# A change to a kernel

A Trainium2 kernel in Tile. Each change is traced through the code before it is run; then its result is given, and at the end why.

## The inputs

From the reference program:

~~~python
kernel_name = 'mk_prb_d4_jaxref_r8_2ae51d'
~~~

The reference program's inputs, by name, type and shape:

~~~text
L0_attn_x: float32 [16, 256, 128]
L0_attn_log_A: float32 [128, 64]
L0_attn_B_param: float32 [128, 64]
L0_attn_C_param: float32 [128, 64]
L0_attn_D_param: float32 [128]
L0_attn_log_dt: float32 [128]
L0_attn_ln_gamma: float32 [128]
L0_attn_ln_beta: float32 [128]
L0_attn_W_out: float32 [128, 128]
L0_attn_b_out: float32 [128]
L0_ffn_ln_scale: float32 [128]
L0_ffn_ln_bias: float32 [128]
L0_ffn_gate_w: float32 [8, 128]
L0_ffn_Wg: float32 [8, 128, 256]
L0_ffn_Wu: float32 [8, 128, 256]
L0_ffn_Wd: float32 [8, 256, 128]
L0_ffn_sWg: float32 [128, 256]
L0_ffn_sWu: float32 [128, 256]
L0_ffn_sWd: float32 [256, 128]
L1_attn_Wq: float32 [128, 128]
L1_attn_Wk: float32 [128, 128]
L1_attn_Wv: float32 [128, 128]
L1_attn_Wo: float32 [128, 128]
L1_attn_bo: float32 [128]
L1_ffn_w_gate: int32 [384, 128]
L1_ffn_w_up: int32 [384, 128]
L1_ffn_w_down: int32 [128, 384]
L2_attn_Wq: float32 [128, 128]
L2_attn_bq: float32 [128]
L2_attn_Wk: float32 [128, 128]
L2_attn_bk: float32 [128]
L2_attn_Wv: float32 [128, 128]
L2_attn_bv: float32 [128]
L2_attn_Wo: float32 [128, 128]
L2_attn_bo: float32 [128]
L2_ffn_w1_w: float32 [512, 128]
L2_ffn_w1_s: float32 [512]
L2_ffn_w2_w: float32 [512, 128]
L2_ffn_w2_s: float32 [512]
L2_ffn_h1_w: float32 [512, 512]
L2_ffn_h1_s: float32 [512]
L2_ffn_h2_w: float32 [512, 512]
L2_ffn_h2_s: float32 [512]
L2_ffn_w3_w: float32 [128, 512]
L2_ffn_w3_s: float32 [128]
L3_attn_Wq: float32 [128, 128]
L3_attn_Wk: float32 [128, 128]
L3_attn_Wv: float32 [128, 128]
L3_attn_Wo: float32 [128, 128]
L3_ffn_cn_w1: float32 [128, 128]
L3_ffn_cn_b1: float32 [128]
L3_ffn_cn_w2: float32 [128, 64]
L3_ffn_cn_b2: float32 [64]
L3_ffn_cn_w3: float32 [64, 32]
L3_ffn_cn_b3: float32 [32]
L3_ffn_cn_w4: float32 [32, 1]
L3_ffn_cn_b4: float32 [1]
L3_ffn_gc_w1: float32 [128, 64]
L3_ffn_gc_b1: float32 [64]
L3_ffn_gc_w2: float32 [64, 32]
L3_ffn_gc_b2: float32 [32]
L3_ffn_gc_w3: float32 [32, 1]
L3_ffn_gc_b3: float32 [1]
L3_ffn_adaptive_range: float32 [1]
~~~

## The kernel

This version passes the check below. Parts that the changes do not touch are left out, as marked.

~~~python
from contextlib import ExitStack, contextmanager
import numpy as np
import concourse.bass as bass
import concourse.tile as tile
from concourse import mybir
from concourse._compat import with_exitstack
F32 = mybir.dt.float32
BF16 = mybir.dt.bfloat16
I32 = mybir.dt.int32
AF = mybir.ActivationFunctionType
ALU = mybir.AluOpType
AX = mybir.AxisListType
PSUM = bass.MemoryType.PSUM
DRAM = bass.MemoryType.DRAM
P = 128
B, S, D = 16, 256, 128
NBLK = 8
NT = 4
E = 8
EPS = 1e-5
ISQ = float(1.0 / np.sqrt(8.0))
NEG = -1e30
HALVES = (range(0, 4), range(4, 8))
SLOTS = 256
TILES = B * S // SLOTS + E - 1
CONST = dict(ident=128, bones=128, twist=128, hmask=2, hone=2, pick=128, after=64, before=64)
CONST0 = dict(fine=16, coarse=16, rank=8, upper=128, fills=8, lower=64, tileno=TILES, rowno=1)
PK0 = dict(log_a=64, bpar=64, cpar=64, log_dt=64, dpar=32, lns=1, lnb=1, gate=8, gamma=1, beta=1, wout=128, bout=128)
PK1 = dict(wq=256, wk=256, wv=128, wo=128)
# ... lines 30 to 36 stand in the diff
    for name, n in spec.items():
        out[name] = slice(at, at + n)
        at += n
    return out, at
@with_exitstack
def program(ctx: ExitStack, tc: tile.TileContext, x, consts, consts0, rows, pk0, w0s, w0e, pk1, pk1i, pk2, pk3, out):
    nc = tc.nc
    cp = ctx.enter_context(tc.tile_pool(name="keep", bufs=1))
    dp = ctx.enter_context(tc.tile_pool(name="dram", bufs=1, space=DRAM))
    psum = {}
    def bank(name):
        return psum["now"].tile([P, 512], F32, tag="ps", name=name)
# ... lines 49 to 51 left out
    def banks(singles, pairs):
        with ExitStack() as st:
            tag = f"{len(psum)}_{singles}"
            psum["now"] = st.enter_context(
                tc.tile_pool(name=f"ps{tag}", bufs=singles, space=PSUM, reuse_waits="tile")
            )
            if pairs:
                psum["pairs"] = st.enter_context(
                    tc.tile_pool(name=f"pp{tag}", bufs=pairs, space=PSUM, reuse_waits="tile")
                )
            psum[tag] = True
            yield
    order = mybir.DependencyInfo(mybir.DependencyClass.NoSync, mybir.DependencyReason.DATA)
    def load(pool, src, spec, name, dt=F32, eng=None, behind=None):
# ... lines 66 to 68 left out
        if behind:
            tc.add_manual_dep(d.ins, behind.ins.name, order, reason="not ahead of it")
        return {k: t[:, s] for k, s in cols.items()}
    X = [cp.tile([P, NT, D], F32, tag=f"x{i}", name=f"x{i}") for i in range(NBLK)]
    xv = x.rearrange("(i n p) d -> i p n d", p=P, n=NT)
    ov = out.rearrange("(i n p) d -> i p n d", p=P, n=NT)
    xin = [nc.sync.dma_start(out=X[0], in_=xv[0])]
    early = ctx.enter_context(ExitStack())
    wp = early.enter_context(tc.tile_pool(name="l0w", bufs=1))
    W0 = load(wp, pk0, PK0, "pk0", eng=nc.scalar)
    W0.update(load(wp, consts0, CONST0, "consts0", eng=nc.scalar))
    C = load(cp, consts, CONST, "consts", eng=nc.scalar)
    for i in range(1, NBLK):
        xin.append(nc.sync.dma_start(out=X[i], in_=xv[i]))
    row = cp.tile([P, 2, D], F32, tag="row", name="row")
    ident = C["ident"]
# ... lines 85 to 87 left out
    xT = [cp.tile([P, 512], F32, tag=f"xT{i}", name=f"xT{i}") for i in range(NBLK)]
    def mm(o, l, r, start=True, stop=True):
        nc.tensor.matmul(o, l, r, start=start, stop=stop)
    def inv_std(pool, mv, n, name):
        v = pool.tile([P, n], F32, tag="rvar", name=f"v_{name}")
        r = pool.tile([P, n], F32, tag="rstd", name=name)
        nc.gpsimd.tensor_tensor(v, mv[:, :, 1], power[:, 0:n], ALU.add)
        nc.gpsimd.tensor_tensor(r, v, power[:, 16 : 16 + n], ALU.pow)
        return r
# ... lines 97 to 101 left out
        for _ in range(3):
# ... lines 103 to 106 left out
    def stats(pool, src, mv, name):
        st = pool.tile([P, NT, 6], F32, tag="bst", name=name)
        for t in range(NT):
            nc.vector.bn_stats(st[:, t, :], src[:, t, :])
            nc.vector.bn_aggr(mv[:, t, :], st[:, t, :])
    def normalise(dst, src, mv, r, at):
        for t in range(NT):
            nc.vector.tensor_scalar(
                dst[:, t, :], src[:, t, :], mv[:, at + t, 0:1], r[:, at + t : at + t + 1],
                ALU.subtract, ALU.mult,
            )
    def transpose4(src, name):
        ps = bank(name)
        for t in range(NT):
            nc.tensor.transpose(ps[:, t * P : (t + 1) * P], src[:, t, :], ident)
        return ps
    negm = []
    for n in range(2):
        t = cp.tile([P, 4, 2, 4, 2, 16], F32, tag=f"negm{n}", name=f"negm{n}")
        nc.gpsimd.memset(t, 0.0)
        negm.append(t)
    vals = []
    for n in range(2):
        t = cp.tile([P, 8, 8, 2, 16], F32, tag=f"vals{n}", name=f"vals{n}")
        nc.gpsimd.memset(t, 0.0)
        for j in range(2):
            nc.gpsimd.memset(t[64 * j : 64 * j + 64, :, :, j, 8:9], 1.0)
        vals.append(t)
    pick, after, before = (cp.tile([P, n], BF16, tag=k, name=k) for k, n in (("pick", 128), ("after", 64), ("before", 64)))
    def norm_steps(pool, blocks, layer, into=None):
        n = len(blocks) * NT
# ... lines 138 to 145 stand in the diff
            yield
            ps = transpose4(t, f"xnT{layer}_{i}")
            nc.scalar.copy(xT[i], ps)
            yield
    with early, banks(8, 0), tc.tile_pool(name="l0", bufs=2) as sp:
        shared = wp.tile([P, 6, 128], F32, tag="shared", name="shared")
        nc.sync.dma_start(out=shared.rearrange("p a b -> p (a b)"), in_=w0s)
        nc.sync.dma_start(out=row, in_=rows)
        W1 = load(cp, pk1, PK1, "pk1", eng=nc.sync)
        ones2 = wp.tile([P, P], F32, tag="ones2", name="ones2")
        nc.vector.memset(ones2, 1.0)
        sync = mybir.DependencyInfo(mybir.DependencyClass.Sync, mybir.DependencyReason.DATA)
        Z = wp.tile([P, 3, B, D], F32, tag="Z", name="Z")
# ... lines 159 to 161 left out
        for hf in range(2):
            XS.append(dp.tile([TILES * SLOTS, D], F32, tag=f"XS{hf}", name=f"XS{hf}"))
            YS.append(dp.tile([TILES * SLOTS, D], F32, tag=f"YS{hf}", name=f"YS{hf}"))
            flat = XS[hf].rearrange("(p n) d -> p n d", p=P)
            n = TILES * SLOTS // P
            fills.append([(flat[:, k : min(k + B, n), :], zero[:, 0 : min(B, n - k), :]) for k in range(0, n, B)])
        HN = NBLK // 2 * NT
        N = NBLK * NT
        scatters = [[], []]
        xn = [wp.tile([P, NT, D], F32, tag=f"xn{i}", name=f"xn{i}") for i in range(NBLK)]
        small = lambda name, hf, *shape: sp.tile([P, *shape], F32, tag=name, name=f"{name}_{hf}")
        V = nc.vector
        mvs, lgs = {}, {}
        def clear(hf):
            for o, i in fills[hf]:
                zeroed[hf].append(nc.sync.dma_start(out=o, in_=i))
        def spread(hf, ns):
            if hf not in mvs:
                mvs[hf] = small("mv0", hf, HN, 2)
            for n in ns:
                stats(sp, X[HALVES[hf][n]], mvs[hf][:, n * NT : (n + 1) * NT, :], f"st0_{hf}{n}")
        def scales(hf):
            mv = mvs[hf]
            v = small("rv0", hf, 2, HN)
            V.tensor_scalar(v[:, 0], mv[:, :, 1], EPS, None, ALU.add)
# ... lines 187 to 197 left out
        def plain(hf, n, by_act):
            i = HALVES[hf][n]
            mv, r, _, off, _, _ = mvs[hf]
# ... lines 201 to 234 left out
        slots = cp.tile([P, 2, 2, HN], I32, tag="slots", name="slots")
        top = [cp.tile([P, N], F32, tag=f"m{k}", name=f"m{k}") for k in range(2)]
        rows_of = wp.tile([P, 2, TILES], I32, tag="rows", name="rows")
        def route(hf):
# ... lines 239 to 241 left out
            wide = lambda a: a.unsqueeze(2).to_broadcast([P, HN, E])
# ... lines 243 to 295 left out
            base = full("base")
# ... lines 297 to 318 left out
        def scatter(hf, n, k):
# ... lines 320 to 325 left out
            for z in zeroed[hf]:
                tc.add_manual_dep(d.ins, z.ins.name, sync, reason="zeros before slots")
# ... lines 328 to 427 left out
        def again(i):
            return wp.tile([P, NT, D], F32, tag=f"xn{i}", name=f"xn1_{i}")
        def shared_expert(i):
# ... lines 431 to 441 left out
            xf = X[i].rearrange("p t d -> p (t d)")
            nc.vector.tensor_tensor(xf, xf, py, ALU.add)
        jobs = [(hf, j) for hf in range(2) for j in range(TILES)]
        live, experts = {}, {}
# ... lines 446 to 468 left out
        def turn_slots(k):
# ... lines 470 to 473 left out
            v["xT"] = sp.tile([P, SLOTS], F32, tag="xsT", name=f"xsT{k}", bufs=3)
# ... lines 475 to 509 left out
        def mixed(i):
            po = bank(f"po0_{i}")
            for t in range(NT):
                mm(po[:, t * P : (t + 1) * P], yT[:, t % 2, 2 * i + t // 2, :], mix, t == 0, t == NT - 1)
            xf = X[i].rearrange("p t d -> p (t d)")
# ... lines 515 to 522 left out
        with tc.manual_schedule(engines=ordered):
# ... lines 524 to 569 left out
        with tc.manual_schedule(engines=ordered):
# ... lines 571 to 589 left out
        with tc.manual_schedule(engines=ordered):
# ... lines 591 to 605 left out
        with tc.manual_schedule(engines=ordered | {mybir.EngineType.Pool}):
# ... lines 607 to 613 left out
            for k in range(NJ):
# ... lines 615 to 629 left out
                if 0 <= n < 12:
                    combine(0, n)
                    if n == 7:
                        norms.append(norm_steps(sp, (0, 1), 1, again))
                    if n == 11:
                        norms.append(norm_steps(sp, (2,), 1, again))
                if norms and next(norms[0], True):
                    norms.pop(0)
            for f in norms:
                for _ in f:
                    pass
        for k, t in (("pick", pick), ("after", after), ("before", before)):
            nc.vector.tensor_copy(t, C[k])
        left = [(0, n) for n in range(12, HN)] + [(1, n) for n in range(HN)]
        for hn in left[:6]:
            fetch_outputs(*hn)
        def rest():
            waiting = left[6:]
            for k in range(0, len(left), 2):
                for hn in left[k : k + 2]:
                    combine(*hn)
                    if waiting:
                        fetch_outputs(*waiting.pop(0))
                yield
                done = left[k + 1]
                if done[1] % NT == NT - 1:
                    yield from norm_steps(fp, (HALVES[done[0]][done[1] // NT],), 1)
    lp = ctx.enter_context(tc.tile_pool(name="late", bufs=1))
    W3 = load(lp, pk3, PK3, "pk3", eng=nc.sync, behind=stored)
    fp = ctx.enter_context(tc.tile_pool(name="work", bufs=2))
    until2 = ctx.enter_context(ExitStack())
    W2 = load(until2.enter_context(tc.tile_pool(name="late2", bufs=1)), pk2, PK2, "pk2", eng=nc.sync, behind=stored)
    def norm_half(blocks, layer, keep=None):
        mv = fp.tile([P, 4 * NT, 2], F32, tag="mv", name=f"mv{layer}_{blocks[0]}")
        for n, i in enumerate(blocks):
            stats(fp, X[i], mv[:, n * NT : (n + 1) * NT, :], f"st{layer}_{i}")
        r = inv_std(fp, mv, 4 * NT, f"r{layer}_{blocks[0]}")
        made = {}
        for n, i in enumerate(blocks):
            t = (keep or fp).tile([P, NT, D], F32, tag=f"xn{i}" if keep else "xn", name=f"xn{layer}_{i}")
            made[i] = t
            normalise(t, X[i], mv, r, n * NT)
# ... lines 672 to 678 stand in the diff
        def project(i):
            name = f"{layer}_{i}"
            t = blk[i] = dict(cx=ap_.tile([P, NT, D], F32, tag="cx", name=f"cx_{name}", bufs=3))
            for k in ("Qp", "Kp"):
                t[k] = ap_.tile([P, 2, 512], F32, tag=k, name=f"{k}_{name}")
            for k in ("Qm", "Km"):
                t[k] = ap_.tile([P, 2, 8, 2, 64], F32, tag=k, name=f"{k}_{name}")
            for T in range(2):
                ps = bank(f"pq{T}_{name}")
                mm(ps, w["wq"][:, T * P : (T + 1) * P], xT[i])
                nc.scalar.copy(t["Qp"][:, T, :], ps)
                for j in range(2):
                    nc.scalar.activation(t["Qm"][:, T, :, j, :], chunks(ps), AF.Copy, scale=C["hmask"][:, j : j + 1])
                yield
            for T in range(2):
                ps = bank(f"pk{T}_{name}")
                mm(ps, w["wk"][:, T * P : (T + 1) * P], xT[i])
                nc.scalar.copy(t["Kp"][:, T, :], ps)
                for j in range(2):
                    nc.vector.tensor_scalar(
                        t["Km"][:, T, :, j, :], chunks(t["Kp"][:, T, :]), C["hmask"][:, j : j + 1],
                        C["hone"][:, j : j + 1], ALU.mult, ALU.add,
                    )
                yield
            ps = bank(f"pv_{name}")
            for c in range(8):
                for j in range(2):
                    mm(
                        ps[64 * j : 64 * j + 64, c * 64 : (c + 1) * 64],
                        xT[i][:, c * 64 : (c + 1) * 64], w["wv"][:, 64 * j : 64 * j + 64],
                    )
            for j in range(2):
                r = slice(64 * j, 64 * j + 64)
                nc.scalar.copy(vals[i % 2][r, :, :, j, 0:8], ps[r].rearrange("p (c h k) -> p c h k", c=8, h=8))
            yield
        def score(tiles, lhs, rhs, parts, wide, cut, mask):
            for T in range(2):
                for c, at, k0, k1 in parts:
                    for g in range(4):
                        r = slice(32 * g, 32 * g + 32)
# ... lines 719 to 733 left out
        def maxima(i, bl, step):
# ... lines 735 to 744 left out
            wide = 128 if step == 2 else 256
# ... lines 746 to 778 left out
        def weights(i, bl, step):
# ... lines 780 to 786 left out
            wide = 128 if step == 2 else 256
            E = t["E", bl, step] = ap_.tile([P, 4, 2 * wide], F32, tag=f"E{step}", name=f"E{step}_{name}", bufs=1)
# ... lines 789 to 792 left out
            for n in range(2):
                nc.scalar.activation(E[:, 2 * n : 2 * n + 2, :], se[n][:, :, 0 : 2 * wide], AF.Exp, scale=ISQ)
                if late:
                    for _, at in parts:
                        d = E.rearrange("p g (t q) -> p g t q", t=2)[:, 2 * n : 2 * n + 2, :, at : at + 64]
                        for j in range(2):
                            r = slice(64 * j, 64 * j + 64)
                            nc.gpsimd.affine_select(
                                out=d[r], in_=d[r], pattern=[[0, 2], [0, 2], [1, 64]], compare_op=ALU.is_ge, fill=0.0,
                                base=0, channel_multiplier=-1,
                            )
        def context(i, bl):
            t, name = blk[i], f"{layer}_{i}_{bl}"
            ps = bank(f"av_{name}")
            for n, (c, step, at, wide) in enumerate(((0, 0, 0, 256), (1, 1, 64, 256), (3, 1, 0, 256), (2, 2, 0, 128))):
                nq = 256 - 64 * c
                for T in range(2):
                    for g in range(4):
                        mm(
                            ps[32 * g : 32 * g + 32, (T + 1) * S - nq : (T + 1) * S],
                            vals[i % 2][:, 4 * bl + c, 4 * T + g].rearrange("p j k -> p (j k)"),
                            t["E", bl, step][:, g, T * wide + at : T * wide + at + nq], n == 0 and T == 0, n == 3 and T == 1,
                        )
            cu = t["cu", bl] = ap_.tile([P, 2, S], F32, tag="cu", name=f"cu_{name}")
            nc.scalar.copy(cu, ps.rearrange("p (t q) -> p t q", t=2))
        def divide(i, bl):
            t, name = blk[i], f"{layer}_{i}_{bl}"
            ps = bank(f"cu_{name}")
            for c in range(2):
                for T in range(2):
                    nc.tensor.transpose(
                        ps[:, (2 * c + T) * P : (2 * c + T + 1) * P], t["cu", bl][:, T, c * P : (c + 1) * P], ident
                    )
            p3 = ps.rearrange("p (h k) -> p h k", k=16)
            rd = ap_.tile([P, 32, 1], F32, tag="rd", name=f"rd_{name}")
            nc.vector.reciprocal(rd, p3[:, :, 8:9])
            nc.vector.tensor_tensor(
                t["cx"][:, 2 * bl : 2 * bl + 2, :].rearrange("p c (h k) -> p (c h) k", k=8), p3[:, :, 0:8],
                rd.to_broadcast([P, 32, 8]), ALU.mult,
            )
        def turn(i):
            name = f"{layer}_{i}"
            ps = transpose4(blk[i]["cx"], f"cxT_{name}")
            cT[i] = kp_.tile([P, 512], F32, tag="cT", name=f"cT_{name}", bufs=keep)
            nc.scalar.copy(cT[i], ps)
        seqs = [(i, bl) for i in blocks for bl in range(2)]
# ... lines 839 to 844 stand in the diff
                now, last, old = (seqs[k] if 0 <= k < len(seqs) else None for k in (s, s - 1, s - 2))
                if now and now[1] == 0 and now[0] != blocks[-1]:
                    coming = project(blocks[blocks.index(now[0]) + 1])
                for step in range(3):
                    if now:
# ... lines 850 to 855 stand in the diff
                        if turns:
                            turn(turns.pop())
                    elif step > 0:
                        next(coming, None)
                    if dense:
                        dense(s, 2 * step, cT)
                    if last:
                        weights(*last, step)
                    if old and step == (1 if late else 0):
                        divide(*old)
                        if old[1] == 1:
                            turns.append(old[0])
                    if step == 0:
                        next(coming, None)
                    if dense:
                        dense(s, 2 * step + 1, cT)
                if now:
                    shift(*now)
                if s < 3:
                    next(beside, None)
                if dense:
                    dense(s, 6, cT)
            for i in turns:
                turn(i)
            if dense:
                dense(len(seqs) + 2, 6, cT)
        return cT
    with tc.tile_pool(name="l1w", bufs=1) as wp:
        I1 = load(wp, pk1i, PK1I, "pk1i", dt=I32)
# ... lines 885 to 890 left out
        def gate(i, c):
            ps = bank(f"g1_{i}_{c}")
            mm(ps, F1["gate"][:, c * P : (c + 1) * P], xT[i])
            t = hs[i, c] = wp.tile([P, 512], F32, tag="h", name=f"h1_{i}_{c}", bufs=4)
            nc.scalar.activation(t, ps, AF.Tanh, scale=0.5)
            hs[i, c] = (t, ps)
        def up(i, c):
            t, g = hs[i, c]
            nc.vector.scalar_tensor_tensor(t, t, 1.0, g, ALU.add, ALU.mult)
            ps = bank(f"u1_{i}_{c}")
            mm(ps, F1["up"][:, c * P : (c + 1) * P], xT[i])
            nc.vector.tensor_tensor(t, t, ps, ALU.mult)
            hs[i, c] = t
        def down(i, cT):
            po = bank(f"po1_{i}")
            for t in range(NT):
                ot, ts_ = po[:, t * P : (t + 1) * P], slice(t * P, (t + 1) * P)
                for c in range(3):
                    mm(ot, hs[i, c][:, ts_], F1["down"][:, c * P : (c + 1) * P], c == 0, False)
                mm(ot, cT[i][:, ts_], W1["wo"], False, True)
            xf = X[i].rearrange("p t d -> p (t d)")
            nc.vector.tensor_tensor(xf, xf, po, ALU.add)
            nc.vector.tensor_tensor(X[i], X[i], row[:, 0].unsqueeze(1).to_broadcast([P, NT, D]), ALU.add)
        def dense(s, gap, cT):
            i, odd = s // 2 - 1, s % 2
            if s == 2 and gap == 0:
                whole()
            if 0 <= i < NBLK and (gap, odd) in ((2, 0), (2, 1)):
                gate(i, odd)
            if 0 <= i < NBLK and (gap, odd) in ((3, 0), (3, 1)):
                up(i, odd)
                if odd:
                    gate(i, 2)
            if 0 <= i < NBLK and (gap, odd) == (6, 1):
                up(i, 2)
            if (gap, odd) == (6, 0) and i >= 1:
# ... lines 927 to 939 stand in the diff
            w3, W2["w3"].rearrange("p (c o) -> p c o", c=4), W2["s3"].unsqueeze(1).to_broadcast([P, 4, 128]), ALU.mult
        )
        def window(i):
            qkv = []
            for n in ("q", "k", "v"):
                ps = bank(f"p{n}2_{i}")
                mm(ps, W2["w" + n], xT[i])
                t = sp.tile([P, 2, S], F32, tag=n + "2", name=f"{n}2_{i}")
                nc.scalar.activation(t.rearrange("p b s -> p (b s)"), ps, AF.Identity, bias=W2["b" + n])
                qkv.append(t)
            yield
            q, k, v = qkv
            sc = []
            for j in range(3):
                pr = sp.tile([P, 2, S], F32, tag="pr2", name=f"pr2_{i}_{j}", bufs=3)
                nc.gpsimd.tensor_tensor(pr[:, :, j:], q[:, :, j:], k[:, :, 0 : S - j], ALU.mult)
                ps = bank(f"s2_{i}_{j}").rearrange("p (b s) -> p b s", b=2)
                for b in range(2):
                    mm(ps[:, b, j:], C["bones"], pr[:, b, j:])
                sc.append(ps)
            m = sp.tile([P, 2, S], F32, tag="m2", name=f"m2_{i}")
# ... lines 961 to 963 left out
            den = sp.tile([P, 2, S], F32, tag="den2", name=f"den2_{i}")
            y = sp.tile([P, 2, S], F32, tag="y2", name=f"y2_{i}")
            for j in range(3):
                e = den if j == 0 else sp.tile([P, 2, S], F32, tag="e2", name=f"e2_{i}_{j}")
                nc.vector.tensor_tensor(e[:, :, j:], sc[j][:, :, j:], m[:, :, j:], ALU.subtract)
                nc.scalar.activation(e[:, :, j:], e[:, :, j:], AF.Exp, scale=ISQ)
                if j == 0:
                    nc.gpsimd.tensor_tensor(y, e, v, ALU.mult)
                else:
                    ev = sp.tile([P, 2, S], F32, tag="ev2", name=f"ev2_{i}_{j}")
                    nc.gpsimd.tensor_tensor(ev[:, :, j:], e[:, :, j:], v[:, :, 0 : S - j], ALU.mult)
                    nc.vector.tensor_tensor(y[:, :, j:], y[:, :, j:], ev[:, :, j:], ALU.add)
                    nc.vector.tensor_tensor(den[:, :, j:], den[:, :, j:], e[:, :, j:], ALU.add)
            nc.vector.reciprocal(den, den)
# ... lines 978 to 992 stand in the diff
                    mm(pb, W2["w2"][:, c * P : (c + 1) * P], xT[i])
                    nc.scalar.activation(h0[:, c, :], pa, AF.Silu, scale=W2["s1"][:, c : c + 1])
                    nc.vector.scalar_tensor_tensor(
                        h0[:, c, :], pb, W2["s2"][:, c : c + 1], h0[:, c, :], ALU.mult, ALU.mult
                    )
                yT = next(steps)
                prev = h0
# ... lines 1000 to 1011 stand in the diff
                nc.vector.tensor_tensor(X[i], X[i], row[:, 1].unsqueeze(1).to_broadcast([P, NT, D]), ALU.add)
                for t in range(NT):
                    ot, ts_ = po[:, t * P : (t + 1) * P], slice(t * P, (t + 1) * P)
                    mm(ot, yT[:, ts_], W2["wo"], True, False)
                    for c in range(4):
                        mm(ot, prev[:, c, ts_], w3[:, c, :], False, c == 3)
# ... lines 1018 to 1211 stand in the diff
    for name, a in parts.items():
        a = np.asarray(a)
        out[: a.shape[0], cols[name]] = a
    return out
def constants():
    i = np.arange(P)
    twist = np.zeros((P, P), np.float32)
    for to, of, sign in ((0, 64, 1), (32, 96, -1), (64, 0, -1), (96, 32, 1)):
        twist[of + np.arange(32), to + np.arange(32)] = sign
    slot, odd = i % 16, (i // 16) % 2
    own = odd[:, None] == np.arange(2)[None, :]
    return pack(CONST, dict(
        ident=np.eye(P),
        bones=(i[:, None] // 8 == i[None, :] // 8),
        twist=twist,
# ... lines 1227 to 1229 left out
        after=np.where(np.arange(64)[None, :] > (i % 64)[:, None], NEG, 0.0),
        before=np.where(np.arange(64)[None, :] < (i % 64)[:, None], NEG, 0.0),
    )), pack(CONST0, dict(
        fine=np.broadcast_to(15 - np.arange(16), (P, 16)),
        coarse=np.broadcast_to(240 - 16 * np.arange(16), (P, 16)),
        rank=np.broadcast_to(8 - np.arange(8), (P, 8)),
        upper=i[:, None] < i[None, :],
        fills=np.broadcast_to(SLOTS * np.arange(8), (P, 8)),
        lower=np.broadcast_to((np.arange(E)[None, :] < np.arange(E)[:, None]).reshape(1, -1), (P, E * E)),
        tileno=np.broadcast_to(np.arange(TILES), (P, TILES)),
        rowno=i[:, None],
    ))
def per_partition(v, rows=P):
    return np.asarray(v).reshape(-1, rows).T
def across(v, n=P):
    v = np.asarray(v).reshape(1, -1)
    return np.broadcast_to(v, (n, v.shape[1]))
def chunked(w):
    w = np.asarray(w)
    return w.reshape(-1, P, w.shape[1]).transpose(1, 0, 2).reshape(P, -1)
def paired(w):
    return np.asarray(w).reshape(P, 8, 2, 8).transpose(0, 2, 1, 3).reshape(P, 128)
def states(a):
    return np.asarray(a).reshape(2, 64, 64).transpose(0, 2, 1).reshape(P, 64)
def direct(d):
    out = np.zeros((4, 32, 2, 16), np.float32)
    out[:, 15] = np.asarray(d).reshape(2, 16, 4).transpose(2, 0, 1)
    return out.reshape(P, 32)
def headed(w):
# ... lines 1259 to 1269 stand in the diff
    a1 = {k[8:]: a for k, a in v.items() if k.startswith("L1_attn_")}
    f1 = {k[7:]: a for k, a in v.items() if k.startswith("L1_ffn_")}
    a2 = {k[8:]: a for k, a in v.items() if k.startswith("L2_attn_")}
    f2 = {k[7:]: a for k, a in v.items() if k.startswith("L2_ffn_")}
    a3 = {k[8:]: a for k, a in v.items() if k.startswith("L3_attn_")}
    f3 = {k[7:]: a for k, a in v.items() if k.startswith("L3_ffn_")}
    ex = np.zeros((P, E + 1, 6, 128), np.float32)
    for e in range(E + 1):
        g, u, d = (f0["sWg"], f0["sWu"], f0["sWd"]) if e == 0 else (f0["Wg"][e - 1], f0["Wu"][e - 1], f0["Wd"][e - 1])
        ex[:, e, 0:2] = np.asarray(g).reshape(P, 2, 128)
        ex[:, e, 2:4] = np.asarray(u).reshape(P, 2, 128)
        ex[:, e, 4:6] = np.asarray(d).reshape(2, P, 128).transpose(1, 0, 2)
    rows = np.stack([across(b) for b in (a1["bo"], a2["bo"])], 1)
    col = lambda b: np.asarray(b).reshape(-1, 1)
    consts, consts0 = constants()
    return {
        "x": np.asarray(a0["x"]).reshape(B * S, D),
# ... lines 1287 to 1289 left out
        "pk0": pack(PK0, dict(
            log_a=states(a0["log_A"]), bpar=states(a0["B_param"]), cpar=states(a0["C_param"]),
            log_dt=states(np.broadcast_to(col(a0["log_dt"]), (P, 64))), dpar=direct(a0["D_param"]), lns=col(f0["ln_scale"]), lnb=col(f0["ln_bias"]), gate=np.asarray(f0["gate_w"]).T,
            gamma=col(a0["ln_gamma"]), beta=col(a0["ln_beta"]), wout=np.asarray(a0["W_out"]).T,
            bout=across(a0["b_out"]),
        )),
        "w0s": ex[:, 0].reshape(P, -1),
        "w0e": ex[:, 1:].transpose(1, 0, 2, 3).reshape(E * P, -1),
        "pk1": pack(PK1, dict(wq=headed(a1["Wq"]), wk=headed(a1["Wk"]), wv=paired(a1["Wv"]), wo=a1["Wo"])),
        "pk1i": pack(PK1I, dict(
            gate=np.asarray(f1["w_gate"]).T, up=np.asarray(f1["w_up"]).T, down=chunked(np.asarray(f1["w_down"]).T),
        ), np.int32),
        "pk2": pack(PK2, dict(
            wq=np.asarray(a2["Wq"]).T, wk=np.asarray(a2["Wk"]).T, wv=np.asarray(a2["Wv"]).T, wo=np.asarray(a2["Wo"]).T,
            bq=col(a2["bq"]), bk=col(a2["bk"]), bv=col(a2["bv"]),
            s1=per_partition(f2["w1_s"]), s2=per_partition(f2["w2_s"]), t1=per_partition(f2["h1_s"]),
            t2=per_partition(f2["h2_s"]), s3=across(f2["w3_s"]),
            w1=np.asarray(f2["w1_w"]).T, w2=np.asarray(f2["w2_w"]).T,
            h1=chunked(np.asarray(f2["h1_w"]).T), h2=chunked(np.asarray(f2["h2_w"]).T), w3=chunked(np.asarray(f2["w3_w"]).T),
        )),
        "pk3": pack(PK3, dict(
# ... lines 1311 to 1317 stand in the diff
        )),
    }
def kernel(**inputs):
    import concourse.bacc as bacc
    from concourse.bass_utils import run_bass_kernel_spmd
    nc = bacc.Bacc("TRN2", target_bir_lowering=False, num_devices=1)
    arrays, args = {}, []
    for name, a in layout(inputs).items():
        a = np.ascontiguousarray(a)
        arrays[f"in_{name}"] = a
        args.append(nc.dram_tensor(f"in_{name}", a.shape, mybir.dt.from_np(a.dtype), kind="ExternalInput").ap())
    args.append(nc.dram_tensor("out_0", (B * S, D), F32, kind="ExternalOutput").ap())
# ... lines 1330 to 1332 left out
    return r.results[0]["out_0"].reshape(B, S, D)
~~~

## The check

Each version is built for the chip and then run in the instruction-level simulator with its race detector on. The run must end, and the outputs must be finite and agree with the reference within bounds. A version can fail by a data race, a semaphore race, a deadlock, NaN or inf, wrong values, a read of memory that it has not written, or a refusal by the build. The simulator fills memory that was never written with NaN and refuses most reads of bytes that still belong to an earlier tile. Tile gives a tile its slot at its first write; tiles of one tag take their slots in the order in which the code first writes them, while other ready work may be reordered; a deadlock over slots is found when the kernel is built. The race detector takes semaphore waits and drains, with what follows from them, as order. Queue order serves between TensorE's matmuls and transposes, except in the row-tile case below; on another engine it does not order a compute instruction's write after an earlier compute instruction's read, whatever the distance. It also counts as data races, when nothing orders them, two engines on one PSUM bank and 32-partition quadrant, reads included; two matmuls from different row tiles of one tiling mode into one bank and quadrant; and two Pool instructions in which different Q7 cores both read or both write the same 16 partitions, the cores being counted from each operand's start partition. A wait on an engine's compute instruction covers its earlier compute instructions. Most reads of SBUF or PSUM bytes last written under another tensor's name are refused, padding included.

## Change 1, to the kernel above

~~~diff
--- before.py
+++ after.py
@@ -30,7 +30,7 @@
 PK1I = dict(gate=384, up=384, down=384)
 PK2 = dict(wq=128, wk=128, wv=128, wo=128, bq=1, bk=1, bv=1, s1=4, s2=4, t1=4, t2=4, s3=128,
            w1=512, w2=512, h1=2048, h2=2048, w3=512)
-PK3 = dict(wq=256, wk=256, wv=128, wo=128, c1=128, c2=64, c3=32, c4=128, cd=4, g1=64, g2=32, g3=128,
+PK3 = dict(wq=256, wk=256, wv=128, wo=128, c1=128, c2=64, c3=32, c4=128, g1=64, g2=32, g3=128,
            cb1=1, cb2=1, cb3=1, cb4=1, gb1=1, gb2=1, gb3=1, ar=1)
 def columns(spec):
     at, out = 0, {}
@@ -138,8 +138,9 @@
         mv = pool.tile([P, n, 2], F32, tag="mvs", name=f"mv{layer}_{blocks[0]}")
         for k, i in enumerate(blocks):
             stats(pool, X[i], mv[:, k * NT : (k + 1) * NT, :], f"st{layer}_{i}")
-            yield
-        r = inv_std(pool, mv, n, f"r{layer}_{blocks[0]}")
+            if i == blocks[-1]:
+                r = inv_std(pool, mv, n, f"r{layer}_{blocks[0]}")
+            yield
         for k, i in enumerate(blocks):
             t = into(i) if into else pool.tile([P, NT, D], F32, tag="xn", name=f"xn{layer}_{i}")
             normalise(t, X[i], mv, r, k * NT)
@@ -672,7 +673,7 @@
             ps = transpose4(t, f"xnT{layer}_{i}")
             nc.scalar.copy(xT[i], ps)
         return made
-    def attention(ap_, kp_, blocks, w, layer, beside=iter(()), dense=None, keep=NBLK):
+    def attention(ap_, kp_, blocks, w, layer, beside=iter(()), dense=None, keep=2, early=()):
         cT, blk = {}, {}
         chunks = lambda a: a.rearrange("p (c k) -> p c k", c=8)
         halves = lambda a: a.rearrange("p (t c) -> p t c", t=2)
@@ -839,6 +840,8 @@
         with tc.manual_schedule(engines={mybir.EngineType.PE, mybir.EngineType.Activation, mybir.EngineType.DVE}):
             for _ in project(blocks[0]):
                 pass
+            for _ in early:
+                pass
             coming = iter(())
             turns = []
             for s in range(len(seqs) + 2):
@@ -850,6 +853,8 @@
                         maxima(*now, step)
                     if step < 2:
                         next(beside, None)
+                    if dense and step == 0:
+                        dense(s, -1, cT)
                     if step == 0 and old:
                         context(*old)
                     if step == 2 and s % 2 == 0:
@@ -927,13 +932,84 @@
                 down(i - 1, cT)
         with banks(2, 3), tc.tile_pool(name="l1a", bufs=2) as sp:
             attention(sp, wp, range(NBLK), W1, 1, rest(), dense, 2)
-    xn3p = ctx.enter_context(tc.tile_pool(name="l3n", bufs=1, side="right"))
-    xn3 = {}
-    def kept(i):
-        t = xn3[i] = (xn3p if i in HALVES[0] else fp).tile(
-            [P, NT, D], F32, tag=f"xn{i}" if i in HALVES[0] else "xn", name=f"xn3_{i}"
-        )
-        return t
+    np_ = ctx.enter_context(tc.tile_pool(name="net", bufs=1, side="right"))
+    hb4, hg3, c2, ar2 = (np_.tile([P, 1], F32, tag=k, name=k) for k in ("hb4", "hg3", "c2", "ar2"))
+    for t, k, f in ((hb4, "cb4", 0.5), (hg3, "gb3", 0.5), (c2, "ar", 0.3), (ar2, "ar", 2.0)):
+        nc.vector.tensor_scalar(t, W3[k], f, None, ALU.mult)
+    coupled = {}
+    def coupling(p, keep):
+        two = (2 * p, 2 * p + 1)
+        base = np_.tile([P, 4], F32, tag=f"base{p}", name=f"base{p}")
+        gx = np_.tile([P, 4], F32, tag="gx", name=f"gx{p}")
+        for cyc in range(3):
+            x = xT if cyc == 0 else coupled
+            h1 = []
+            for i in two:
+                ps = bank(f"c1_{i}_{cyc}")
+                mm(ps, W3["c1"], x[i])
+                h1.append(np_.tile([P, 512], F32, tag="c1", name=f"c1_{i}_{cyc}", bufs=2))
+                nc.scalar.activation(h1[-1], ps, AF.Gelu, bias=W3["cb1"])
+            if cyc == 0:
+                for n, i in enumerate(two):
+                    nc.vector.tensor_reduce(
+                        gx[:, 2 * n : 2 * n + 2], xT[i].rearrange("p (b s) -> p b s", b=2), AX.X, ALU.add
+                    )
+                nc.vector.tensor_scalar(gx, gx, 1.0 / S, None, ALU.mult)
+            yield
+            ps = bank(f"c2_{p}_{cyc}")
+            for n in range(2):
+                mm(ps[64 * n : 64 * n + 64], W3["c2"], h1[n])
+            h2 = np_.tile([P, 512], F32, tag="c2", name=f"c2_{p}_{cyc}")
+            nc.scalar.activation(h2, ps, AF.Gelu, bias=W3["cb2"])
+            if cyc == 0:
+                ps = bank(f"gc1_{p}")
+                mm(ps[0:64, 0:4], W3["g1"], gx)
+                g1 = np_.tile([64, 4], F32, tag="g1", name=f"g1_{p}")
+                nc.scalar.activation(g1, ps[0:64, 0:4], AF.Gelu, bias=W3["gb1"][0:64])
+            yield
+            ps = bank(f"c3_{p}_{cyc}")
+            for n in range(2):
+                r = slice(64 * n, 64 * n + 64)
+                mm(ps[32 * n : 32 * n + 32], W3["c3"][r], h2[r])
+            h3 = np_.tile([64, 512], F32, tag="c3", name=f"c3_{p}_{cyc}")
+            nc.scalar.activation(h3, ps[0:64], AF.Gelu, bias=W3["cb3"][0:64])
+            if cyc == 0:
+                ps = bank(f"gc2_{p}")
+                mm(ps[0:32, 0:4], W3["g2"][0:64], g1)
+                g2 = np_.tile([32, 4], F32, tag="g2", name=f"g2_{p}")
+                nc.scalar.activation(g2, ps[0:32, 0:4], AF.Gelu, bias=W3["gb2"][0:32])
+            yield
+            cs = []
+            for n, i in enumerate(two):
+                r = slice(32 * n, 32 * n + 32)
+                ps = bank(f"c4_{i}_{cyc}")
+                mm(ps, W3["c4"][r], h3[r])
+                c = np_.tile([P, 2, S], F32, tag="c4", name=f"c4_{i}_{cyc}", bufs=2)
+                nc.scalar.activation(c.rearrange("p b s -> p (b s)"), ps, AF.Tanh, bias=hb4, scale=0.5)
+                cs.append(c)
+            if cyc == 0:
+                ps = bank(f"gc3_{p}")
+                mm(ps[:, 0:4], W3["g3"][0:32], g2)
+                nc.scalar.activation(base, ps[:, 0:4], AF.Tanh, bias=hg3, scale=0.5)
+                nc.vector.tensor_scalar(base, base, 0.35, 0.35 + 0.15 - 0.5, ALU.mult, ALU.add)
+                nc.vector.tensor_scalar(base, base, ar2, 0.1, ALU.mult, ALU.add)
+            yield
+            for n, i in enumerate(two):
+                c = cs[n]
+                ps = bank(f"tw_{i}_{cyc}")
+                mm(ps, C["twist"], x[i])
+                for b in range(2):
+                    k = 2 * n + b
+                    nc.vector.tensor_scalar(c[:, b], c[:, b], c2, base[:, k : k + 1], ALU.mult, ALU.add)
+                c = c.rearrange("p b s -> p (b s)")
+                nc.vector.tensor_tensor(c, c, ps, ALU.mult)
+                if cyc == 0:
+                    y = keep.tile([P, 512], F32, tag=f"y{i}", name=f"y{i}")
+                else:
+                    y = coupled[i]
+                nc.vector.tensor_tensor(y, x[i], c, ALU.add)
+                coupled[i] = y
+            yield
     with banks(8, 0), tc.tile_pool(name="l2w", bufs=1) as wp, tc.tile_pool(name="l2", bufs=2) as sp:
         w3 = wp.tile([P, 4, 128], F32, tag="w3s", name="w3s")
         nc.vector.tensor_tensor(
@@ -978,15 +1054,17 @@
             yT = sp.tile([P, 512], F32, tag="yT2", name=f"yT2_{i}")
             nc.vector.tensor_tensor(yT, y.rearrange("p b s -> p (b s)"), den.rearrange("p b s -> p (b s)"), ALU.mult)
             yield yT
-        ahead = iter(())
+        ahead, net = iter(()), iter(())
         for blocks in HALVES:
             norm_half(blocks, 2)
             for i in blocks:
                 if i > 0:
-                    ahead = norm_steps(fp, (i - 1,), 3, kept)
+                    ahead = norm_steps(fp, (i - 1,), 3)
+                if i in (3, 5, 7):
+                    net = coupling((i - 3) // 2, np_)
                 steps = window(i)
                 next(steps)
-                h0 = sp.tile([P, 4, 512], F32, tag="h0", name=f"h0_{i}")
+                h0 = sp.tile([P, 4, 512], F32, tag="hid", name=f"h0_{i}", bufs=4)
                 for c in range(4):
                     pa, pb = bank(f"a2_{i}_{c}"), bank(f"b2_{i}_{c}")
                     mm(pa, W2["w1"][:, c * P : (c + 1) * P], xT[i])
@@ -1000,12 +1078,14 @@
                 for wn, sn in (("h1", "t1"), ("h2", "t2")):
                     for _ in range(2):
                         next(ahead, None)
-                    hn = sp.tile([P, 4, 512], F32, tag=wn, name=f"{wn}_{i}")
+                    hn = sp.tile([P, 4, 512], F32, tag="hid", name=f"{wn}_{i}", bufs=4)
                     wv = W2[wn].rearrange("p (c o) -> p c o", c=4)
                     for c in range(4):
                         ps = bank(f"{wn}_{i}_{c}")
                         for kc in range(4):
                             mm(ps, wv[:, kc, c * P : (c + 1) * P], prev[:, kc, :], kc == 0, kc == 3)
+                            if kc == 3 or kc == 1 and i == NBLK - 1:
+                                next(net, None)
                         nc.scalar.activation(hn[:, c, :], ps, AF.Gelu, scale=W2[sn][:, c : c + 1])
                     prev = hn
                 po = bank(f"po2_{i}")
@@ -1018,194 +1098,28 @@
                 xf = X[i].rearrange("p t d -> p (t d)")
                 nc.vector.tensor_tensor(xf, xf, po, ALU.add)
     until2.close()
-    with tc.tile_pool(name="l3w", bufs=1) as wp:
-        hb4 = wp.tile([P, 1], F32, tag="hb4", name="hb4")
-        nc.vector.tensor_scalar(hb4, W3["cb4"], 0.5, None, ALU.mult)
-        hg3 = wp.tile([P, 1], F32, tag="hg3", name="hg3")
-        nc.vector.tensor_scalar(hg3, W3["gb3"], 0.5, None, ALU.mult)
-        c2 = wp.tile([P, 1], F32, tag="c2", name="c2")
-        nc.vector.tensor_scalar(c2, W3["ar"], 0.3, None, ALU.mult)
-        ar2 = wp.tile([P, 1], F32, tag="ar2", name="ar2")
-        nc.vector.tensor_scalar(ar2, W3["ar"], 2.0, None, ALU.mult)
-        with banks(2, 3), tc.tile_pool(name="l3a", bufs=2) as sp:
-            gx = wp.tile([P, B], F32, tag="gx", name="gx")
-            def means():
-                yield from norm_steps(fp, (NBLK - 1,), 3, kept)
-                for i in range(NBLK):
-                    nc.vector.tensor_reduce(
-                        gx[:, 2 * i : 2 * i + 2], xT[i].rearrange("p (b s) -> p b s", b=2), AX.X, ALU.add
-                    )
-                    yield
-                nc.vector.tensor_scalar(gx, gx, 1.0 / S, None, ALU.mult)
-                yield
-            cTs = attention(sp, wp, range(NBLK), W3, 3, means())
-        with banks(4, 0), tc.tile_pool(name="l3t", bufs=4, space=PSUM, reuse_waits="tile") as tp, \
-                tc.tile_pool(name="l3", bufs=2, reuse_waits="tile") as sp:
-            base = wp.tile([P, B], F32, tag="base", name="base")
-            def context_net():
-                ps = bank("gc1")
-                mm(ps[0:64, 0:B], W3["g1"], gx)
-                g1 = sp.tile([64, B], F32, tag="g1", name="g1")
-                nc.scalar.activation(g1, ps[0:64, 0:B], AF.Gelu, bias=W3["gb1"][0:64])
-                ps = bank("gc2")
-                mm(ps[0:32, 0:B], W3["g2"][0:64], g1)
-                g2 = sp.tile([32, B], F32, tag="g2", name="g2")
-                nc.scalar.activation(g2, ps[0:32, 0:B], AF.Gelu, bias=W3["gb2"][0:32])
-                ps = bank("gc3")
-                mm(ps[:, 0:B], W3["g3"][0:32], g2)
-                nc.scalar.activation(base, ps[:, 0:B], AF.Tanh, bias=hg3, scale=0.5)
-                nc.vector.tensor_scalar(base, base, 0.35, 0.35 + 0.15 - 0.5, ALU.mult, ALU.add)
-                nc.vector.tensor_scalar(base, base, ar2, 0.1, ALU.mult, ALU.add)
-            h1, h2, h3, tws, olds = {}, {}, {}, {}, {}
-            turn = [None, None]
-            def first(hf, cyc, ns):
-                for n in ns:
-                    i = HALVES[hf][n]
-                    ps = bank(f"c1_{i}_{cyc}")
-                    mm(ps, W3["c1"], xT[i])
-                    h1[i] = sp.tile([P, 512], F32, tag="c1", name=f"c1_{i}_{cyc}", bufs=8)
-                    nc.scalar.activation(h1[i], ps, AF.Gelu, bias=W3["cb1"])
-            def second(hf, cyc):
-                for p in range(2):
-                    ps = bank(f"c2_{hf}{p}_{cyc}")
-                    for n in range(2):
-                        mm(ps[64 * n : 64 * n + 64], W3["c2"], h1[HALVES[hf][2 * p + n]])
-                    h2[hf, p] = sp.tile([P, 512], F32, tag="c2", name=f"c2_{hf}{p}_{cyc}", bufs=4)
-                    nc.scalar.activation(h2[hf, p], ps, AF.Gelu, bias=W3["cb2"])
-            def third(hf, cyc):
-                ps = bank(f"c3_{hf}_{cyc}")
-                for n in range(4):
-                    r = slice(64 * (n % 2), 64 * (n % 2) + 64)
-                    mm(ps[32 * n : 32 * n + 32], W3["c3"][r], h2[hf, n // 2][r])
-                h3[hf] = sp.tile([P, 512], F32, tag="c3", name=f"c3_{hf}_{cyc}", bufs=3)
-                nc.scalar.activation(h3[hf], ps, AF.Gelu, bias=W3["cb3"])
-            def columns_of(hf, cyc):
-                ps = bank(f"cd_{hf}_{cyc}")
-                for t in range(NT):
-                    mm(ps[:, 4 * t : 4 * t + 4], h3[hf][:, t * P : (t + 1) * P], W3["cd"])
-                c = sp.tile([P, 2, 2, 4], F32, tag="cc", name=f"cc_{hf}_{cyc}", bufs=4)
-                nc.scalar.activation(c.rearrange("p b t n -> p (b t n)"), ps[:, 0:16], AF.Tanh, bias=hb4, scale=0.5)
-                of = base[:, 8 * hf : 8 * hf + 8].rearrange("p (n b) -> p b n", b=2)
-                V = nc.vector
-                for b in range(2):
-                    V.scalar_tensor_tensor(
-                        c[:, b], c[:, b], c2, of[:, b].unsqueeze(1).to_broadcast([P, 2, 4]), ALU.mult, ALU.add
-                    )
-                if cyc == 0 or hf == 1:
-                    turn[hf] = (None, c)
-                    return
-                a, b = (sp.tile([P, 2, 2, 4], F32, tag=k, name=f"{k}_{hf}_{cyc}", bufs=4) for k in "ab")
-                pa, pb = turn[hf]
-                V.tensor_tensor(a, pb, c, ALU.mult)
-                if pa is None:
-                    V.tensor_scalar(a, a, -1.0, 1.0, ALU.mult, ALU.add)
-                    V.tensor_tensor(b, pb, c, ALU.add)
-                else:
-                    V.tensor_tensor(a, pa, a, ALU.subtract)
-                    V.tensor_tensor(b, pa, c, ALU.mult)
-                    V.tensor_tensor(b, b, pb, ALU.add)
-                turn[hf] = (a, b)
-            def twists(hf, cyc):
-                for n, i in enumerate(HALVES[hf]):
-                    ps = tws[i] = tp.tile([P, 512], F32, tag="tw", name=f"tw_{i}_{cyc}")
-                    mm(ps, C["twist"], xT[i])
-                    for b in range(2):
-                        v = slice(b * S, (b + 1) * S)
-                        nc.vector.scalar_tensor_tensor(
-                            xT[i][:, v], ps[:, v], base[:, 2 * i + b : 2 * i + b + 1], xT[i][:, v], ALU.mult, ALU.add
-                        )
-            def fourth(hf, cyc):
-                for n, i in enumerate(HALVES[hf]):
-                    r = slice(32 * n, 32 * n + 32)
-                    ps = bank(f"c4_{i}_{cyc}")
-                    mm(ps, W3["c4"][r], h3[hf][r])
-                    c = sp.tile([P, 512], F32, tag="c4", name=f"c4_{i}_{cyc}", bufs=4)
-                    nc.scalar.activation(c, ps, AF.Tanh, bias=hb4, scale=0.5)
-                    nc.vector.scalar_tensor_tensor(c, c, c2, tws[i], ALU.mult, ALU.mult)
-                    (nc.gpsimd, nc.vector)[n % 2].tensor_tensor(xT[i], xT[i], c, ALU.add)
-            def attended(hf):
-                for i in HALVES[hf]:
-                    po = tp.tile([P, 512], F32, tag="tw", name=f"po3_{i}")
-                    for t in range(NT):
-                        ts_ = slice(t * P, (t + 1) * P)
-                        mm(po[:, ts_], cTs[i][:, ts_], W3["wo"], True, hf == 0)
-                        if hf == 1:
-                            mm(po[:, ts_], xT[i][:, ts_], ident, False, True)
-                    xf = X[i].rearrange("p t d -> p (t d)")
-                    nc.vector.tensor_tensor(xf, xf, po, ALU.add)
-            col = lambda v, n: v.rearrange("p b t n -> p (b t) n")[:, :, n]
-            def finish_first():
-                a, b = turn[0]
-                nb = sp.tile([P, 2, 2, 4], F32, tag="nb", name="nb")
-                nc.vector.tensor_scalar(nb, b, -1.0, None, ALU.mult)
-                for n, i in enumerate(HALVES[0]):
-                    x, y = X[i], xn3[i]
-                    wide = lambda v, k: col(v, n).unsqueeze(2).to_broadcast([P, NT, k])
-                    quarter = lambda v, k: v[:, :, 32 * k : 32 * k + 32]
-                    m = sp.tile([P, NT, D], F32, tag="m", name=f"m_{i}", bufs=4)
-                    for k, of, v in ((0, 2, b), (1, 3, nb), (2, 0, nb), (3, 1, b)):
-                        nc.gpsimd.tensor_tensor(quarter(m, k), quarter(y, of), wide(v, 32), ALU.mult)
-                    nc.gpsimd.tensor_tensor(y, y, wide(a, D), ALU.mult)
-                    nc.vector.tensor_tensor(x, x, y, ALU.add)
-                    nc.vector.tensor_tensor(x, x, m, ALU.add)
-                    nc.sync.dma_start(out=ov[i], in_=x)
-            last = {}
-            def turn_second():
-                for i in HALVES[1]:
-                    ps = last[i] = tp.tile([P, 512], F32, tag="tw", name=f"tx3_{i}")
-                    for t in range(NT):
-                        mm(ps[:, t * P : (t + 1) * P], xT[i][:, t * P : (t + 1) * P], C["twist"])
-            def finish_second():
-                for n, i in enumerate(HALVES[1]):
-                    x = X[i]
-                    for t in range(NT):
-                        nc.vector.scalar_tensor_tensor(
-                            x[:, t], last[i][:, t * P : (t + 1) * P], col(turn[1][1], n)[:, t : t + 1], x[:, t],
-                            ALU.mult, ALU.add,
-                        )
-                    nc.sync.dma_start(out=ov[i], in_=x)
-            engines = {mybir.EngineType.PE, mybir.EngineType.Activation, mybir.EngineType.DVE, mybir.EngineType.Pool}
-            with tc.manual_schedule(engines=engines):
-                first(0, 0, range(0, 2))
-                context_net()
-                first(0, 0, range(2, 4))
-                attended(0)
-                second(0, 0)
-                twists(0, 0)
-                first(1, 0, range(0, 2))
-                third(0, 0)
-                first(1, 0, range(2, 4))
-                fourth(0, 0)
-                second(1, 0)
-                columns_of(0, 0)
-                twists(1, 0)
-                for cyc in (1, 2):
-                    first(0, cyc, range(0, 2))
-                    third(1, cyc - 1)
-                    first(0, cyc, range(2, 4))
-                    fourth(1, cyc - 1)
-                    second(0, cyc)
-                    columns_of(1, cyc - 1)
-                    if cyc == 1:
-                        twists(0, cyc)
-                    else:
-                        attended(1)
-                    first(1, cyc, range(0, 2))
-                    third(0, cyc)
-                    first(1, cyc, range(2, 4))
-                    if cyc == 1:
-                        fourth(0, cyc)
-                        second(1, cyc)
-                        columns_of(0, cyc)
-                        twists(1, cyc)
-                    else:
-                        columns_of(0, cyc)
-                        second(1, cyc)
-                        finish_first()
-                turn_second()
-                third(1, 2)
-                columns_of(1, 2)
-                finish_second()
+    with banks(2, 3), tc.tile_pool(name="l3w", bufs=1) as wp, tc.tile_pool(name="l3a", bufs=2) as sp:
+        net = coupling(NBLK // 2 - 1, wp)
+        def output(i, cT):
+            po = bank(f"po3_{i}")
+            for t in range(NT):
+                ts_ = slice(t * P, (t + 1) * P)
+                mm(po[:, ts_], cT[i][:, ts_], W3["wo"], True, False)
+                mm(po[:, ts_], coupled[i][:, ts_], ident, False, True)
+            xf = X[i].rearrange("p t d -> p (t d)")
+            nc.vector.tensor_tensor(xf, xf, po, ALU.add)
+            nc.sync.dma_start(out=ov[i], in_=X[i])
+        def between(s, gap, cT):
+            if s == 0:
+                for _ in range(2):
+                    next(net, None)
+            if gap == 2 and s % 2 == 1 and s >= 5:
+                output((s - 5) // 2, cT)
+            if s == 2 * NBLK + 2:
+                output(NBLK - 1, cT)
+        for _ in norm_steps(fp, (NBLK - 1,), 3):
+            pass
+        attention(sp, wp, range(NBLK), W3, 3, dense=between)
 def pack(spec, parts, dtype=np.float32):
     cols, n = columns(spec)
     out = np.zeros((P, n), dtype)
@@ -1259,11 +1173,6 @@
     out = np.zeros((P, 16, 16), np.float32)
     out[:, :, 0:8] = np.asarray(w).reshape(P, 16, 8)
     return out.reshape(P, 256)
-def apart(w):
-    out = np.zeros((4, 32, 4), np.float32)
-    for j in range(4):
-        out[j, :, j] = np.asarray(w).reshape(32)
-    return out.reshape(P, 4)
 def layout(v):
     a0 = {k[8:]: a for k, a in v.items() if k.startswith("L0_attn_")}
     f0 = {k[7:]: a for k, a in v.items() if k.startswith("L0_ffn_")}
@@ -1311,7 +1220,7 @@
             wq=headed(np.asarray(a3["Wq"]).T), wk=headed(np.asarray(a3["Wk"]).T), wv=paired(np.asarray(a3["Wv"]).T),
             wo=np.asarray(a3["Wo"]).T,
             c1=f3["cn_w1"], c2=f3["cn_w2"], c3=np.tile(np.asarray(f3["cn_w3"]), (2, 1)),
-            c4=np.tile(np.broadcast_to(np.asarray(f3["cn_w4"]), (32, P)), (4, 1)), cd=apart(f3["cn_w4"]),
+            c4=np.tile(np.broadcast_to(np.asarray(f3["cn_w4"]), (32, P)), (4, 1)),
             g1=f3["gc_w1"], g2=f3["gc_w2"], g3=np.broadcast_to(np.asarray(f3["gc_w3"]), (32, P)),
             cb1=col(f3["cn_b1"]), cb2=np.tile(col(f3["cn_b2"]), (2, 1)), cb3=np.tile(col(f3["cn_b3"]), (4, 1)), cb4=across(f3["cn_b4"]),
             gb1=col(f3["gc_b1"]), gb2=col(f3["gc_b2"]), gb3=across(f3["gc_b3"]), ar=across(f3["adaptive_range"]),
~~~

### Trace

1. The hunks in order.
 - PK3 loses `cd`, and `layout` loses `cd=apart(...)`.
 - `norm_steps` moves `inv_std` before the last block's yield.
 - `attention` gets `keep=2` and `early=()`, drains `early`, and calls `dense(s, -1, cT)` at step 0.
 - A right-side pool `net` (bufs=1) and a generator `coupling(p, keep)` replace `xn3p`/`kept`. Its tags are c1 (2), c2, g1, c3, g2, c4 (2), gx, base{p}, y{i}, hb4, hg3, ar2.
 - The layer-2 loop creates `net` for i in (3, 5, 7) and steps it inside the h1/h2 matmuls. Tags h0, h1, h2 merge into `hid` with bufs=4.
 - The layer-3 tail becomes attention plus `output` through `between`.

2. PK3 columns. `pack` iterates `parts` and indexes `cols[name]`. Both the spec and the dictionary drop `cd`, so widths agree, and no printed line still reads `W3["cd"]`. Closed.

3. `norm_steps`. `r` is assigned when `i == blocks[-1]`, after the last `stats`. For (0, 1): stats 0, yield, stats 1, inv_std, yield, normalise. For a single block the yield count stays: stats plus inv_std, yield, normalise, yield, transpose with copy, yield. Closed.

4. Tag `c2` in pool `net`. The constant tile `c2` is made by `for k in ("hb4", "hg3", "c2", "ar2")` with `tag=k`, so it is a [P, 1] tile of tag "c2" in a pool with bufs=1. In `coupling`, `h2 = np_.tile([P, 512], F32, tag="c2", name=f"c2_{p}_{cyc}")` uses the same pool and the same tag with the default single buffer. The language gives tiles of one tag the shared `bufs` slots, sized to the largest. The constant takes the one slot at `nc.vector.tensor_scalar(t, W3[k], f, None, ALU.mult)`. The first `h2` is written by `nc.scalar.activation(h2, ps, AF.Gelu, bias=W3["cb2"])`. Does the constant still have readers after that? The later line `nc.vector.tensor_scalar(c[:, b], c[:, b], c2, base[:, k : k + 1], ALU.mult, ALU.add)` reads `c2` in the fifth step of cyc 0.

5. Following that cycle for p=0, cyc=0. `h2` needs the slot of constant `c2`. The release of constant `c2` depends on all its accessors, which include the `tensor_scalar` just quoted. That instruction works on `c`, written by the Tanh from `ps` = c4 matmul of `h3`; `h3` comes from the c3 matmul, whose operand is `h2[r]`. So `h2`'s first write waits for a read that depends on `h2` itself. Further readers follow in cyc 1 and 2 and in p=1 to 3. Is the parameter name shadowed? Inside `coupling` the names assigned are base, gx, x, h1, ps, h2, g1, h3, g2, cs, c, y; `c2` remains the enclosing tile. The loop variable `t` does not alter it either. The tags thus collide genuinely: the loop tile is not named by variable, because `tag=` is explicit in both.

6. Could the release be generated at the tile's next allocation instead, letting `h2` overwrite early? The release depends on all accessors, and the slot is given at first write. If the old tile was released before its later reads, the simulator would refuse the read as bytes last written under another tile's name. By the stated rule, the wait comes first: the scheduler cannot allocate `h2`, nor anything behind it. A deadlock over slots is found at build time.

7. Other tags in `net`: `hb4`, `hg3`, `ar2` have no second user. `c1` has 2 buffers and two tiles per cycle; both are read by the c2 matmuls of the same cycle. `c4` has 2 and both are consumed by the y additions. `c3`, `g1`, `g2`, `gx` have one each, and their readers come before the next first write in code order. These close.

8. Does something earlier stop the build? In layer 2 the `hid` tag has 4 buffers for three tiles per block: h0, h1, h2 of block i, then h0 of i+1. At h0 of i+2 the slot users lie in the past and the last reader of each, the w3 matmul group, is issued before the next block's h1. No cycle there.

9. Stepping `net`. Each generator has five yields per cycle, 15 in all. Block 3 gives kc == 3 for 4 chunks and 2 layers, 8 steps, and block 4 another 8, which covers 15. The same holds for blocks 5 and 6. Block 7 alone gets two calls per chunk, 16 steps. The generators therefore all finish, and the xT reads of pair p lie where `norm_steps` for layer 3 has run: at i=3, `ahead` makes xT[2], while pair 0 uses xT[0] and xT[1], written in blocks 1 and 2. No early read.

10. Matmul operands. c3 writes `ps[32 * n : 32 * n + 32]` from `W3["c3"][r]` and `h2[r]` with r at 64n: n=0 is row tile 0 and n=1 row tile 64, in one bank but in different quadrants (0–31 and 32–63). The bank rule concerns one bank and quadrant, so it closes. The c4 matmul uses rows 32n of both operands and its own bank per block. Accumulation in `output` keeps each t's group sequential, start then stop on its own columns. Closed.

11. The tail. `between` with s=0 is called at gaps -1 and 0 to 6, and then 2 steps each: 8 calls, 16 steps, enough for 15. `output` at s=5, gap 2 handles block 0. `turns.append` occurs when `old[1] == 1`, at s=3, and `turn` runs at step 2 of an even s, s=4, so cT[0] exists by s=5. The last block: old = seqs[15] at s=17, turned after the loop, then the call with s=18 gives `output(7)`. `output(6)` comes at s=17, gap 2, after the turn at s=16. Order closes. `y6`, `y7` come from `keep`=wp, open there.

12. Space. Left-side totals lie partly in omitted lines, so the total cannot be formed. The pool `net` holds, per partition, about 4 KiB for c1, 2 for c2, 2 for c3, 4 for c4 and 12 for y0 to y5, about 24 KiB, against 8 KiB of the removed `xn3p`; the l2 pool lost about 16 KiB, from six hidden tiles of 8 KiB to four. No refusal can be shown.

13. Weighing. The one certain fault is the shared tag "c2" with one slot: a long-lived constant holds it while a working tile, on which the constant's own reader depends, needs it. This is met on every schedule, when the kernel is built, before any data is moved. The forecast is a deadlock over slots.

Verdict before the run: it deadlocks (chance of passing: 4 in 100).

### Result

The version deadlocked.

~~~text
DeadlockException: Deadlock detected!
Tile xn2_5_7905 (needed by I-7906, InstTensorScalarPtr from kernel.py::114) is waiting for a slot of tag 'xn' of pool 'work' (bufs=2); all of that tag's slots are held by xn2_4_7894, xn3_2_7693.
Tile c2_0_0_7726 (needed by I-7727, InstActivation from kernel.py::963) is waiting for a slot of tag 'c2' of pool 'net' (bufs=1); all of that tag's slots are held by c2_6996.
If the tiles on a line above must be live at the same time, raise bufs= for their tag or give some of them another tag.
  line 1239, in kernel: with tile.TileContext(nc) as tc:
~~~

## Trying a fix

Steps 4 and 5 found it: `c2_0_0_7726`, needed by I-7727, waits for the one `c2` slot held by the constant `c2_6996`. The `xn` line, with `xn3_2_7693` held, likely follows from banks queued behind c3. The working tile needs its own tag.

~~~diff
--- before.py
+++ after.py
@@ -960,5 +960,5 @@
             for n in range(2):
                 mm(ps[64 * n : 64 * n + 64], W3["c2"], h1[n])
-            h2 = np_.tile([P, 512], F32, tag="c2", name=f"c2_{p}_{cyc}")
+            h2 = np_.tile([P, 512], F32, tag="h2", name=f"c2_{p}_{cyc}")
             nc.scalar.activation(h2, ps, AF.Gelu, bias=W3["cb2"])
             if cyc == 0:
~~~

With tag `h2` the constant keeps its own slot, and each `h2` is last read by the c3 matmuls of its cycle, before the next one is written. The transposes of `xn3_2` then get their bank, which frees the `xn` slot. The new tag adds only a small padded slot to `net`. The remaining risk is the space total, which rests on left-out lines, or a second fault in the tail, but its counts of steps and slots close. Chance of passing: 80 in 100.

The patched version passed the check.

The pass confirms that tag `h2` on the working tile frees the build from both waits of the message; the patched version was not run on a chip. That the `xn` wait came through queued banks stays inferred, since no run showed the link. The patch cures the fault for the check and adds no order. It gives up nothing of the change. Renaming the constant's tag in the `hb4, hg3, c2, ar2` tuple would mend it equally.

## Why change 1 failed

The rule comes from the language: tiles of one tag in one pool share that tag's `bufs` slots, and a slot is released only after every access to its tile. A tile whose own result a reader of the slot's holder needs can therefore never get that slot.

Before the change the two `c2` tags stood in different pools: the constant in `wp` ("l3w"), the working tile in `sp` ("l3").

On a chip. The build stops while the instructions are being ordered, so no program exists and nothing reaches a chip.

The trace in hindsight. Step 4 found the shared tag and step 5 closed the cycle.

Step 8 is false where it says "the last reader of each, the w3 matmul group". Of the `hid` tiles that group reads only `prev`, which is by then the h2 tile; the last readers of h0 are the h1 matmuls, and those of h1 are the h2 matmuls. Its finding that `hid` makes no cycle stands. Step 5's list of the names assigned in `coupling` is incomplete: `two`, `r` and `k` are assigned there too. None of them is `c2`, so its finding stands.

Recounts agree: 15 yields against 16 calls, 24 KiB for the `net` tiles listed in step 12, 16 KiB saved on hidden tiles.

Step 12 rested on left-out lines for the total. The patched version builds and runs with the same large tiles, `hid` slots and `output` order, which settles those doubts for the check. The trace did not foresee the `xn` line of the message.

To carry over. When tiles are moved into one pool, list every tag in it with its `bufs`, including tags made from a tuple of names. Check that the slots of a tag are never all held by tiles whose later readers depend on the tile that waits for a slot. A long-lived constant that shares a single slot with a working tile is one such case when a later reader of the constant depends on the working tile.
